# A change to a kernel

A Trainium2 kernel in Tile for eight cores. Each change is traced through the code before it is run; then its result is given, and at the end why.

## The inputs

From the reference program:

~~~python
kernel_name = 'mk_adj_preln_d2_adj_r2_16781a'
_drawn_inputs = setup_float32
def setup_float32(seed: int=0):
    np.random.seed(seed)
    _w = jnp.asarray
    def _rec_inputs():
        import jax
        import jax.numpy as jnp
        _gk = jax.random.key(0)
        x = -0.0002928 + 1 * jax.random.normal(jax.random.fold_in(_gk, 1), (4096, 256), jnp.float32)
        _a = jax.random.bernoulli(jax.random.fold_in(_gk, 2), 0.000976562, (4096, 4096))
        _af = _a.astype(jnp.float32)
        adj = _af
        return (x, adj)
    x, adj = _rec_inputs()
    def _L0_gnn_setup():
        import jax, jax.numpy as jnp
        import numpy as np
        N = 4096
        D_IN = 256
        D_OUT = 256
        NEG_BIG = -9000000000000000.0
        key = jax.random.key(0)
        kx, ka, kw, kb, kn, ke = jax.random.split(key, 6)
        x = jax.random.normal(kx, (N, D_IN), dtype=jnp.float32)
        adj = (jax.random.uniform(ka, (N, N)) > 0.9).astype(jnp.float32)
        stdv = 1.0 / np.sqrt(D_OUT)
        weight = jax.random.uniform(kw, (D_IN, D_OUT), minval=-stdv, maxval=stdv, dtype=jnp.float32)
        bias = jax.random.uniform(kb, (D_OUT,), minval=-stdv, maxval=stdv, dtype=jnp.float32)
        node_w = jax.random.uniform(kn, (D_IN, 1), minval=-1.0, maxval=1.0, dtype=jnp.float32)
        stdv_e = 1.0 / np.sqrt(D_IN)
        edge_w = jax.random.uniform(ke, (D_IN, D_IN), minval=-stdv_e, maxval=stdv_e, dtype=jnp.float32)
        return {'x': x, 'adj': adj, 'weight': weight, 'bias': bias, 'node_w': node_w, 'edge_w': edge_w}
    _L0_gnn_all = _L0_gnn_setup()
    _L0_gnn_in = {k: v for k, v in _L0_gnn_all.items() if k in ('weight', 'bias', 'node_w', 'edge_w')}
    del _L0_gnn_all
    def _L1_gnn_setup():
        import jax, jax.numpy as jnp
        import numpy as np
        N = 4096
        DIN = 256
        DOUT = 256
        key = jax.random.key(0)
        k1, k2, k3 = jax.random.split(key, 3)
        H_in = jax.random.normal(k1, (N, DIN), dtype=jnp.float32)
        u = jax.random.uniform(k2, (N, N), dtype=jnp.float32)
        upper = (u < 0.005).astype(jnp.float32)
        upper = jnp.triu(upper, k=1)
        A = upper + upper.T
        limit = np.sqrt(6.0 / (DIN + DOUT)).astype(np.float32)
        W = jax.random.uniform(k3, (DIN, DOUT), dtype=jnp.float32, minval=-limit, maxval=limit)
        return {'H_in': H_in, 'A': A, 'W': W}
    _L1_gnn_all = _L1_gnn_setup()
    _L1_gnn_in = {k: v for k, v in _L1_gnn_all.items() if k in ('W',)}
    del _L1_gnn_all
    return {'x': x, 'adj': adj, 'L0_gnn_weight': _L0_gnn_in['weight'], 'L0_gnn_bias': _L0_gnn_in['bias'], 'L0_gnn_node_w': _L0_gnn_in['node_w'], 'L0_gnn_edge_w': _L0_gnn_in['edge_w'], 'L1_gnn_W': _L1_gnn_in['W']}
def setup_float32(seed=0):
    import zlib
    import numpy as np
    out = dict(_drawn_inputs(seed))
    spreads = {}
    factors = {'L0_gnn_weight': 8.0, 'L0_gnn_node_w': 8.0, 'L0_gnn_edge_w': 8.0}
    for name, (base, spread) in spreads.items():
        noise = np.random.default_rng([zlib.crc32(name.encode()), seed]).standard_normal(out[name].shape)
        drawn = base * np.exp(spread * noise) if base else spread * noise
        out[name] = jnp.asarray(drawn.astype(out[name].dtype))
    for name, factor in factors.items():
        out[name] = (out[name] * factor).astype(out[name].dtype)
    return out
def setup_inputs():
    return {k: jnp.asarray(v).astype(jnp.bfloat16) for k, v in setup_float32(0).items()}
~~~

## The kernel

This version passes the check below.

~~~python
from contextlib import ExitStack
import concourse.bass as bass
from concourse import mybir
from concourse import masks
F32 = mybir.dt.float32
BF = mybir.dt.bfloat16
ALU = mybir.AluOpType
ACT = mybir.ActivationFunctionType
AX = mybir.AxisListType
RG = [list(range(8))]
NEG = -9000000000000000.0
EPS = 1e-5
R8 = ("core_a", "core_b", "hbm")
def input_shard_spec():
    return {"adj": (R8, None), "x": (R8, None)}
def kernel(tc, ins, outs):
    with ExitStack() as es:
        _body(tc, ins, outs, es)
def _body(tc, ins, outs, es):
    nc = tc.nc
    adj, x = ins["adj"], ins["x"]
    W0, B0 = ins["L0_gnn_weight"], ins["L0_gnn_bias"]
    NW, EW, W1 = ins["L0_gnn_node_w"], ins["L0_gnn_edge_w"], ins["L1_gnn_W"]
    out = outs[0]
    V, S, T, G, SP = nc.vector, nc.scalar, nc.tensor, nc.gpsimd, nc.sync
    sb = es.enter_context(tc.sbuf_pool(name="sb", bufs=1))
    wk = es.enter_context(tc.sbuf_pool(name="wk", bufs=2))
    pse = es.enter_context(tc.psum_pool(name="pe", bufs=2))
    pst = es.enter_context(tc.psum_pool(name="pt", bufs=2))
    pso = es.enter_context(tc.psum_pool(name="po", bufs=1))
    psm = es.enter_context(tc.psum_pool(name="pm", bufs=1))
    es.enter_context(tc.manual_schedule())
    def sync_after(late, early, why):
        tc.add_manual_dep(late.ins, early.ins.name,
                          mybir.DependencyInfo(mybir.DependencyClass.Sync, mybir.DependencyReason.DATA), reason=why)
    xs = sb.tile([128, 4, 256], BF, name="xs")
    xv = x[:, :].rearrange("(t p) d -> p t d", p=128)
    SP.dma_start(out=xs[:, 0:1, :], in_=xv[:, 0:1, :])
    ew = sb.tile([128, 2, 256], BF, name="ew")
    SP.dma_start(out=xs[:, 1:2, :], in_=xv[:, 1:2, :])
    SP.dma_start(out=ew[:], in_=EW[:, :].rearrange("(a p) d -> p a d", p=128))
    SP.dma_start(out=xs[:, 2:4, :], in_=xv[:, 2:4, :])
    adjn = [sb.tile([128, 4096], BF, name=f"adjn{t}") for t in range(4)]
    SP.dma_start(out=adjn[0][:], in_=adj[0:128, :])
    nwb = sb.tile([128, 256], BF, name="nwb")
    bb = sb.tile([128, 256], BF, name="bb")
    w0 = sb.tile([128, 2, 256], BF, name="w0")
    w1 = sb.tile([128, 2, 256], BF, name="w1")
    SP.dma_start(out=nwb[:], in_=NW[:, 0:1].rearrange("d o -> o d").broadcast_to([128, 256]))
    nc.scalar.preload_act_table_set("natural_log_exp_and_others")
    ident = sb.tile([128, 128], BF, name="ident")
    masks.make_identity(nc, ident[:])
    identf = sb.tile([128, 128], F32, name="identf")
    V.tensor_copy(identf[:], ident[:])
    onesf = sb.tile([128, 128], F32, name="onesf")
    V.memset(onesf[:], 1.0)
    epst = sb.tile([128, 1], F32, name="epst")
    V.memset(epst[:], EPS)
    hT = [sb.tile([128, 8, 256], BF, name=f"hT{t}", tag=f"hT{t}") for t in range(4)]
    hN = [sb.tile([128, 8, 256], BF, name=f"hN{t}") for t in range(4)]
    la = sb.tile([128, 8, 4], F32, name="la")
    lg = sb.tile([128, 4], F32, name="lg")
    mv1 = sb.tile([128, 4, 2], F32, name="mv1")
    r1 = sb.tile([128, 4], F32, name="r1")
    b1 = sb.tile([128, 4], F32, name="b1")
    hb = sb.tile([128, 4, 256], BF, name="hb")
    hn = sb.tile([128, 4, 256], BF, name="hn")
    hTo = sb.tile([128, 4, 256], BF, name="hTo")
    qT = sb.tile([128, 2, 512], BF, name="qT")
    mm = sb.tile([128, 2, 256], BF, name="mm")
    et = sb.tile([128, 2, 256], BF, name="et")
    sts = {}
    def stats(t):
        sts[t] = wk.tile([128, 6], F32, name="st")
        V.bn_stats(sts[t][:], xs[:, t, :])
    def aggr(t):
        V.bn_aggr(mv1[:, t, :], sts[t][:])
    def rstd(a, b):
        S.activation(r1[:, a:b], mv1[:, a:b, 1], ACT.Ln, bias=epst[:])
        S.activation(r1[:, a:b], r1[:, a:b], ACT.Exp, scale=-0.5)
    def norm(t):
        V.scalar_tensor_tensor(b1[:, t:t + 1], mv1[:, t, 0:1], -1.0, r1[:, t:t + 1], ALU.mult, ALU.mult)
        V.tensor_scalar(hn[:, t, :], xs[:, t, :], r1[:, t:t + 1], b1[:, t:t + 1], ALU.mult, ALU.add)
    tps = {}
    def transp(t):
        tps[t] = pst.tile([128, 2, 128], BF, name="tp", tag="pt")
        for kh in range(2):
            T.transpose(tps[t][:, kh, :], hn[:, t, kh * 128:(kh + 1) * 128], ident[:])
    evs = {}
    def evac_h(t):
        evs[t] = V.tensor_scalar(hTo[:, t, :], tps[t][:].rearrange("p a b -> p (a b)"), 0.0, None, ALU.max)
    def relu_h(t):
        S.activation(hb[:, t, :], xs[:, t, :], ACT.Relu, bias=b1[:, t:t + 1], scale=r1[:, t:t + 1])
    qps = {}
    def q_mm(a, b):
        qp = psm.tile([128, 2, 128], F32, name="qp", tag="pm")
        n = (b - a) * 128
        for k2 in range(2):
            for kh in range(2):
                T.matmul(qp[:, k2, :n], lhsT=mm[:, kh, k2 * 128:(k2 + 1) * 128],
                         rhs=hTo[:, a:b, kh * 128:(kh + 1) * 128], start=(kh == 0), stop=(kh == 1))
        qps[a] = qp
    def q_ev(a, b):
        (V.tensor_copy if a == 0 else S.copy)(qT[:, :, a * 128:b * 128], qps[a][:, :, :(b - a) * 128])
    cc0 = tc.collective(replica_groups=RG, shared_outs=[d[:] for d in hT + hN] + [la[:]], sems=9)
    cc = cc0.__enter__()
    waits = []
    def send(c, dst, src, sem):
        waits.append((dst, sem, c.remote_dma_broadcast_einops(dst[:], src, remote_sem=sem, repeat="R p f -> S p R f")))
    def settle(c):
        for dst, sem, inc in waits:
            c.wait_inc(sem, inc, acquire=[dst[:]])
        waits.clear()
    wz = sb.tile([128, 512], BF, name="wz")
    V.memset(wz[:], 0.0)
    warm = pse.tile([128, 2, 512], F32, name="warm", tag="e")
    for k in range(6):
        T.matmul(warm[:, k % 2, :], lhsT=wz[:, 0:128], rhs=wz[:], start=True, stop=True)
    stats(0)
    aggr(0)
    rstd(0, 1)
    stats(1)
    norm(0)
    transp(0)
    aggr(1)
    rstd(1, 2)
    stats(2)
    aggr(2)
    evac_h(0)
    send(cc, hT[0], hTo[:, 0, :], cc.sems[0])
    etp = pst.tile([128, 2, 2, 128], BF, name="etp", tag="pt")
    for kh in range(2):
        for nh in range(2):
            T.transpose(etp[:, nh, kh, :], ew[:, kh, nh * 128:(nh + 1) * 128], ident[:])
    S.copy(et[:], etp[:].rearrange("p a b c -> p a (b c)"))
    mp = pse.tile([128, 2, 256], F32, name="mp", tag="e")
    for kh in range(2):
        for nh in range(2):
            T.matmul(mp[:, kh, :], lhsT=et[:, nh, kh * 128:(kh + 1) * 128], rhs=et[:, nh, :], start=(nh == 0), stop=(nh == 1))
    norm(1)
    transp(1)
    stats(3)
    aggr(3)
    S.copy(mm[:], mp[:])
    rstd(2, 4)
    evac_h(1)
    send(cc, hT[1], hTo[:, 1, :], cc.sems[1])
    q_mm(0, 1)
    norm(2)
    transp(2)
    q_ev(0, 1)
    norm(3)
    evac_h(2)
    transp(3)
    send(cc, hT[2], hTo[:, 2, :], cc.sems[2])
    evac_h(3)
    send(cc, hT[3], hTo[:, 3, :], cc.sems[3])
    settle(cc)
    hfs = []
    for t in range(4):
        hfs.append(wk.tile([128, 256], F32, name="hf", bufs=4))
        S.activation(hfs[t][:], xs[:, t, :], ACT.Relu, bias=b1[:, t:t + 1], scale=r1[:, t:t + 1])
    for t in range(4):
        relu_h(t)
    def send_n(t, gate):
        send(cc, hN[t], hb[:, t, :], cc.sems[4 + t])
        sync_after(cc.last_trigger, gate, "hN order")
    def LOGIT(t):
        jk = wk.tile([128, 256], F32, name="jk")
        V.tensor_tensor_reduce(jk[:], hfs[t][:], nwb[:], 1.0, 0.0, ALU.mult, ALU.add, lg[:, t:t + 1])
    adjT = sb.tile([128, 32, 512], BF, name="adjT")
    x1 = sb.tile([128, 4, 256], F32, name="x1")
    gb = sb.tile([128, 4, 256], BF, name="gb")
    dinv = sb.tile([128, 4], F32, name="dinv")
    deg4 = sb.tile([128, 4, 4], F32, name="deg4")
    deg1 = sb.tile([128, 4], F32, name="deg1")
    na = sb.tile([128, 4], F32, name="na")
    gA = [sb.tile([128, 8, 256], BF, name=f"gA{t}") for t in range(4)]
    ngm = sb.tile([128, 1], F32, name="ngm")
    cms = [sb.tile([128, 4], F32, name=f"cm{t}") for t in range(4)]
    nmxs = [sb.tile([128, 1], F32, name=f"nmx{t}") for t in range(4)]
    pss = [sb.tile([128, 4], F32, name=f"ps{t}") for t in range(4)]
    scs = [sb.tile([128, 1], F32, name=f"sc{t}") for t in range(4)]
    xbs = [sb.tile([128, 256], F32, name=f"xb{t}") for t in range(4)]
    def pview(ap, c):
        return ap.rearrange("p (r t q) -> p t r q", r=8, t=4)[:, c]
    def r8(ap):
        return ap.rearrange("p (r q) -> p r q", r=8)
    nms, eps_, ems, pbs, pts, ptts, ops, ups = {}, {}, {}, {}, {}, {}, {}, {}
    def NM(n):
        t, c = divmod(n, 4)
        nms[n] = wk.tile([128, 1024], BF, name="nm", bufs=2)
        V.tensor_scalar(r8(nms[n][:]), pview(adjn[t][:], c), 0.0, NEG, ALU.is_le, ALU.mult)
    last_e = {}
    def E(n):
        t, c = divmod(n, 4)
        ep = eps_[n] = pse.tile([128, 2, 512], F32, name="ep", tag="e")
        for hh in range(2):
            for kh in range(2):
                last_e[n] = T.matmul(ep[:, hh, :], lhsT=qT[:, kh, t * 128:(t + 1) * 128],
                         rhs=hT[c][:, 4 * hh:4 * hh + 4, kh * 128:(kh + 1) * 128], start=(kh == 0), stop=(kh == 1))
    def MSK(n):
        t, c = divmod(n, 4)
        ems[n] = wk.tile([128, 1024], F32, name="em", bufs=6)
        V.tensor_tensor_reduce(ems[n][:], eps_[n][:].rearrange("p a b -> p (a b)"), nms[n][:],
                               1.0, -3.0e38, ALU.add, ALU.max, cms[t][:, c:c + 1])
        if c == 3:
            V.tensor_reduce(nmxs[t][:], cms[t][:], axis=AX.X, op=ALU.max, negate=True)
    def EXP(n):
        t, c = divmod(n, 4)
        pbs[n] = wk.tile([128, 1024], BF, name="pb", bufs=5)
        S.activation(pbs[n][:], ems[n][:], ACT.Exp, bias=nmxs[t][:], accum_out=pss[t][:, c:c + 1])
    def MUL(n):
        t, c = divmod(n, 4)
        (G if c > 0 and t > 0 or c == 3 else V).tensor_tensor(r8(pbs[n][:]), r8(pbs[n][:]), pview(adjn[t][:], c), ALU.mult)
    def PT(n):
        pts[n] = pst.tile([128, 8, 128], BF, name="ptp", tag="pt")
        for r in range(8):
            T.transpose(pts[n][:, r, :], pbs[n][:, r * 128:(r + 1) * 128], ident[:])
    def DPT(n):
        ptts[n] = wk.tile([128, 8, 128], BF, name="ptt", bufs=5)
        SP.dma_start_transpose(out=ptts[n][:], in_=pbs[n][:])
    def EVM(n):
        t, c = divmod(n, 4)
        ptts[n] = wk.tile([128, 8, 128], BF, name="ptt", bufs=5)
        V.tensor_tensor(ptts[n][:], pts[n][:], adjT[:].rearrange("p (r t) i -> p t r i", t=4)[:, c, :, t * 128:(t + 1) * 128], ALU.mult)
    def EV(n, eng):
        ptts[n] = wk.tile([128, 8, 128], BF, name="ptt", bufs=5)
        if eng == 0:
            S.copy(ptts[n][:], pts[n][:])
        else:
            V.tensor_copy(ptts[n][:], pts[n][:])
    def PV(n):
        t, c = divmod(n, 4)
        if c == 0:
            ops[t] = pso.tile([128, 2, 128], F32, name="op")
        for dh in range(2):
            for r in range(8):
                T.matmul(ops[t][:, dh, :], lhsT=hN[c][:, r, dh * 128:(dh + 1) * 128], rhs=ptts[n][:, r, :],
                         start=(c == 0 and r == 0 and dh == 0), stop=(c == 3 and r == 7 and dh == 1))
    def DEG(n):
        t, c = divmod(n, 4)
        dj = wk.tile([128, 1024], BF, name="dj", bufs=1)
        S.activation(dj[:], adjn[t][:, c * 1024:(c + 1) * 1024], ACT.Copy, accum_out=deg4[:, t, c:c + 1])
    def SC(t):
        V.reduce_sum(scs[t][:], pss[t][:], axis=AX.X)
        V.reciprocal(scs[t][:], scs[t][:])
        V.tensor_scalar(scs[t][:], scs[t][:], na[:, t:t + 1], None, ALU.mult)
        V.reduce_sum(deg1[:, t:t + 1], deg4[:, t, :], axis=AX.X)
        V.tensor_scalar(deg1[:, t:t + 1], deg1[:, t:t + 1], 1.0, None, ALU.add)
    def XB(t):
        G.tensor_tensor(xbs[t][:], xs[:, t, :], bb[:], ALU.add)
    ots, mvs, r2s, b2s = {}, {}, {}, {}
    def OEV(t):
        ots[t] = wk.tile([128, 2, 128], BF, name="ot")
        V.tensor_copy(ots[t][:], ops[t][:])
    def U(t):
        ups[t] = psm.tile([128, 256], F32, name="up", tag="pm")
        for dh in range(2):
            T.matmul(ups[t][:], lhsT=ots[t][:, dh, :], rhs=w0[:, dh, :], start=(dh == 0), stop=(dh == 1))
    def X1(t):
        V.scalar_tensor_tensor(x1[:, t, :], ups[t][:], scs[t][:], xbs[t][:], ALU.mult, ALU.add)
        st = wk.tile([128, 6], F32, name="st")
        mvs[t] = wk.tile([128, 2], F32, name="mv2")
        V.bn_stats(st[:], x1[:, t, :])
        V.bn_aggr(mvs[t][:], st[:])
        r2s[t] = wk.tile([128, 1], F32, name="r2")
        V.tensor_scalar(r2s[t][:], mvs[t][:, 1:2], EPS, deg1[:, t:t + 1], ALU.add, ALU.mult)
    def LNR(t):
        S.activation(r2s[t][:], r2s[t][:], ACT.Ln)
        S.activation(r2s[t][:], r2s[t][:], ACT.Exp, scale=-0.5)
    def B2(t):
        b2s[t] = wk.tile([128, 1], F32, name="b2")
        V.scalar_tensor_tensor(b2s[t][:], mvs[t][:, 0:1], -1.0, r2s[t][:], ALU.mult, ALU.mult)
    def GR(t):
        S.activation(gb[:, t, :], x1[:, t, :], ACT.Relu, bias=b2s[t][:], scale=r2s[t][:])
    d1 = SP.dma_start(out=adjn[1][:], in_=adj[128:256, :])
    sync_after(d1, evs[2], "adj1 behind hT")
    NM(0)
    E(0)
    for t in range(4):
        LOGIT(t)
    MSK(0)
    send(cc, la, lg[:], cc.sems[8])
    send_n(0, last_e[0])
    send_n(1, last_e[0])
    NM(1)
    E(1)
    q_mm(1, 2)
    q_ev(1, 2)
    MSK(1)
    DEG(0)
    NM(2)
    E(2)
    d2 = SP.dma_start(out=adjn[2][:], in_=adj[256:384, :])
    sync_after(d2, last_e[1], "adj2 behind hN1")
    send_n(2, last_e[2])
    send_n(3, last_e[2])
    settle(cc)
    cc0.__exit__(None, None, None)
    MSK(2)
    DEG(1)
    NM(3)
    E(3)
    q_mm(2, 3)
    q_ev(2, 3)
    MSK(3)
    DEG(2)
    EXP(0)
    E(4)
    q_mm(3, 4)
    q_ev(3, 4)
    NM(4)
    MSK(4)
    MUL(0)
    DEG(3)
    NM(5)
    SP.dma_start(out=bb[:], in_=B0[:].rearrange("(o d) -> o d", o=1).broadcast_to([128, 256]))
    SP.dma_start(out=w0[:], in_=W0[:, :].rearrange("(a p) d -> p a d", p=128))
    def adjt(c):
        SP.dma_start_transpose(out=adjT[:, c * 8:(c + 1) * 8, :], in_=adj[:, c * 1024:(c + 1) * 1024])
    adjt(0)
    SP.dma_start(out=adjn[3][:], in_=adj[384:512, :])
    SP.dma_start(out=w1[:], in_=W1[:, :].rearrange("(a p) d -> p a d", p=128))
    def NODE0():
        lmx = sb.tile([128, 1], F32, name="lmx")
        V.reduce_max(lmx[:], la[:], axis=AX.XY)
        sm = psm.tile([128, 128], F32, name="smt", tag="pm")
        T.transpose(sm[:1, :], lmx[:], identf[:])
        gm = sb.tile([1, 1], F32, name="gm")
        V.reduce_max(gm[:], sm[:1, :], axis=AX.X)
        smb = psm.tile([128, 1], F32, name="smb", tag="pm")
        T.matmul(smb[:], lhsT=onesf[:1, :], rhs=gm[:], start=True, stop=True)
        V.tensor_scalar(ngm[:], smb[:], -1.0, None, ALU.mult)
    def NODE1():
        le = sb.tile([128, 32], F32, name="le")
        ls = sb.tile([128, 1], F32, name="ls")
        S.activation(le[:], la[:].rearrange("p a b -> p (a b)"), ACT.Exp, bias=ngm[:], accum_out=ls[:])
        S.activation(na[:], lg[:], ACT.Exp, bias=ngm[:])
        ssb = psm.tile([128, 1], F32, name="ssb", tag="pm")
        T.matmul(ssb[:], lhsT=onesf[:], rhs=ls[:], start=True, stop=True)
        rs = sb.tile([128, 1], F32, name="rs")
        V.reciprocal(rs[:], ssb[:])
        V.tensor_scalar(na[:], na[:], rs[:], None, ALU.mult)
    yq = []
    fills = [(t, q, dh, r) for t in range(3) for q in range(4) for dh in range(2) for r in range(8)]
    def l1mm(t, q, dh, r, stop=False):
        T.matmul(yq[q][:, dh, :], lhsT=gA[t][:, r, dh * 128:(dh + 1) * 128], rhs=adjT[:, 4 * r + t, q * 128:(q + 1) * 128],
                 start=(t == 0 and r == 0 and dh == 0), stop=stop)
    def L1(k, lim=3):
        if not yq:
            for i in range(2):
                y = pse.tile([128, 2, 512], F32, name="yp", tag="e")
                yq.extend(y[:, j, 0:256].rearrange("p (a b) -> p a b", a=2) for j in range(2))
        for _ in range(k):
            if not fills or fills[0][0] > lim:
                return
            l1mm(*fills.pop(0))
    def L1own(t):
        for dh in range(2):
            T.matmul(yq[t][:, dh, :], lhsT=gb[:, t, dh * 128:(dh + 1) * 128], rhs=ident[:], start=False, stop=False)
    ccg0 = ccg = None
    def sendg(t):
        send(ccg, gA[t], gb[:, t, :], ccg.sems[t])
        settle(ccg)
    dm = range(0)
    pv_at = {n: n + 1 for n in range(16)}
    end_at = {t: pv_at[4 * t + 3] for t in range(4)}
    for n in range(17):
        if n == 4:
            for t in range(4):
                XB(t)
        if n == 9:
            ccg0 = tc.collective(replica_groups=RG, shared_outs=[g[:] for g in gA], sems=4)
            ccg = ccg0.__enter__()
            sendg(0)
        e0 = [t for t in range(3) if end_at[t] == n]
        e1 = [t for t in range(3) if end_at[t] + 1 == n]
        e2 = [t for t in range(3) if end_at[t] + 2 == n]
        if n + 5 < 16:
            E(n + 5)
        if n == 2:
            NODE0()
        if n == 3:
            NODE1()
        for t in e1:
            U(t)
        if n < 16 and n not in dm:
            PT(n)
        for m in range(16):
            if pv_at[m] == n:
                PV(m)
        if n >= 11:
            L1(16 if n < 13 else 22, 0 if n < 13 else 1)
        for t in e2:
            LNR(t)
        if n + 1 < 16:
            EXP(n + 1)
        if n + 5 < 16:
            MSK(n + 5)
        for t in e0:
            SC(t)
        if n + 6 < 16:
            NM(n + 6)
        if n + 1 < 12:
            MUL(n + 1)
            if n + 1 in dm:
                DPT(n + 1)
            if n == 0:
                for a in range(1, 4):
                    adjt(a)
        for t in e2:
            B2(t)
            GR(t)
            if n >= 9:
                sendg(t)
        if 4 <= n + 4 < 16:
            DEG(n + 4)
        if n < 12:
            EV(n, 0 if n % 4 == 1 or n == 3 else 1)
        elif 12 <= n < 16:
            EVM(n)
        for t in e0:
            OEV(t)
        for t in e1:
            X1(t)
        if n == 15:
            SC(3)
    OEV(3)
    U(3)
    X1(3)
    LNR(3)
    B2(3)
    GR(3)
    send(ccg, gA[3], gb[:, 3, :], ccg.sems[3])
    settle(ccg)
    ccg0.__exit__(None, None, None)
    S.activation(dinv[:], deg1[:], ACT.Ln)
    S.activation(dinv[:], dinv[:], ACT.Exp, scale=-0.5)
    L1(1000)
    for t in range(4):
        L1own(t)
    ob = sb.tile([128, 4, 256], BF, name="ob")
    oA = [sb.tile([128, 8, 256], BF, name=f"oA{t}", tag=f"hT{t}") for t in range(4)]
    cco0 = tc.collective(replica_groups=RG, shared_outs=[o[:] for o in oA], sems=4)
    cco = cco0.__enter__()
    ov = out[:, :].rearrange("(r t p) d -> t p r d", r=8, p=128)
    def fin(q):
        yt = wk.tile([128, 2, 128], BF, name="yt")
        V.tensor_copy(yt[:], yq[q])
        zp = psm.tile([128, 256], F32, name="zp", tag="pm")
        for dh in range(2):
            T.matmul(zp[:], lhsT=yt[:, dh, :], rhs=w1[:, dh, :], start=(dh == 0), stop=(dh == 1))
        z = wk.tile([128, 256], F32, name="z")
        S.activation(z[:], zp[:], ACT.Relu, scale=dinv[:, q:q + 1])
        V.tensor_tensor(ob[:, q, :], z[:], x1[:, q, :], ALU.add)
        send(cco, oA[q], ob[:, q, :], cco.sems[q])
        settle(cco)
        SP.dma_start(out=ov[q], in_=oA[q][:])
    def last(q):
        for dh in range(2):
            for r in range(8):
                l1mm(3, q, dh, r, stop=(dh == 1 and r == 7))
    last(0)
    for q in range(4):
        if q < 3:
            last(q + 1)
        fin(q)
    cco0.__exit__(None, None, None)
~~~

## The check

Each version is built for the chip and then run in the instruction-level simulator with its race detector on. The run must end, and the outputs must be finite and agree with the reference within bounds. A version can fail by a data race, a semaphore race, a deadlock, NaN or inf, wrong values, a read of memory that it has not written, or a refusal by the build. The simulator fills memory that was never written with NaN and refuses most reads of bytes that still belong to an earlier tile. Tile gives a tile its slot at its first write; tiles of one tag take their slots in the order in which the code first writes them, while other ready work may be reordered; a deadlock over slots is found when the kernel is built. The race detector takes semaphore waits and drains, with what follows from them, as order. Queue order serves between TensorE's matmuls and transposes, except in the row-tile case below; on another engine it does not order a compute instruction's write after an earlier compute instruction's read, whatever the distance. It also counts as data races, when nothing orders them, two engines on one PSUM bank and 32-partition quadrant, reads included; two matmuls from different row tiles of one tiling mode into one bank and quadrant; and two Pool instructions in which different Q7 cores both read or both write the same 16 partitions, the cores being counted from each operand's start partition. A wait on an engine's compute instruction covers its earlier compute instructions. Most reads of SBUF or PSUM bytes last written under another tensor's name are refused, padding included.

## Change 1, to the kernel above

~~~diff
--- before.py
+++ after.py
@@ -2,6 +2,8 @@
 import concourse.bass as bass
 from concourse import mybir
 from concourse import masks
+from concourse.libnrt import CoreAddress, get_dma_mask_from_physical
+from concourse.replica_groups import logical_to_physical_core_id
 F32 = mybir.dt.float32
 BF = mybir.dt.bfloat16
 ALU = mybir.AluOpType
@@ -454,8 +456,15 @@
         z = wk.tile([128, 256], F32, name="z")
         S.activation(z[:], zp[:], ACT.Relu, scale=dinv[:, q:q + 1])
         V.tensor_tensor(ob[:, q, :], z[:], x1[:, q, :], ALU.add)
-        send(cco, oA[q], ob[:, q, :], cco.sems[q])
-        settle(cco)
+        for arm in tc.SwitchCoreId([mybir.EngineType.Pool]):
+            node, chip = arm.node_id_4, arm.logical - arm.logical % 8
+            phys = [logical_to_physical_core_id(chip + r, node) for r in range(8)]
+            me, to = arm.logical % 8, CoreAddress.from_physical(phys[0])
+            cco.remote_dma(oA[q][:, me, :], ob[:, q, :], remote_sem=cco.sems[q], pid=to.pnc, routing_id=to.rid,
+                           dma_engine_mask=get_dma_mask_from_physical(phys[me], phys[0]))
+            if me == 0:
+                n_inc = sum(get_dma_mask_from_physical(p, phys[0]).bit_count() for p in phys)
+                cco.wait_inc(cco.sems[q], n_inc, acquire=[oA[q][:]])
         SP.dma_start(out=ov[q], in_=oA[q][:])
     def last(q):
         for dh in range(2):
~~~

### Trace

1. Hunks.
 - Hunk 1 adds the imports `CoreAddress`, `get_dma_mask_from_physical` and `logical_to_physical_core_id`. No buffer is touched.
 - Hunk 2, in `fin(q)`, removes `send(cco, oA[q], ob[:, q, :], cco.sems[q])` and `settle(cco)`. It adds a `tc.SwitchCoreId` over the Pool engine with one `cco.remote_dma` per arm and, in the arm with `me == 0`, one `cco.wait_inc`. It touches `oA[q]` (tag `hT{q}`), `ob[:, q, :]` and `cco.sems[q]`. The line `SP.dma_start(out=ov[q], in_=oA[q][:])` stays, outside the switch.

2. Hunk 1. The names are used only inside `fin`. Whether they exist in those modules cannot be read from the code, and nothing in the diff contradicts it.

3. What the removed pair did. `send` called `remote_dma_broadcast_einops(dst[:], src, ..., repeat="R p f -> S p R f")`. Every sender R wrote its `[128, 256]` block into slot R of `oA[q]` on every receiver S. So each of the eight cores got 8 blocks of 128 x 256 BF, 4 KiB per partition, which is the whole of `oA[q]`. `settle` then made every core wait on `cco.sems[q]` with `acquire=[oA[q][:]]`. The SP store on each core therefore read eight freshly landed blocks.

4. What the new arms do, by hand, for q = 0.
 - Arm `logical % 8 == 0`: `me = 0`, `to = phys[0]`; it writes `ob[:, 0, :]` to `oA[0][:, 0, :]` on core 0 and then waits.
 - Arm 3: `me = 3`, `to = phys[0]`; it writes to `oA[0][:, 3, :]` on core 0 and has no wait.
 - Arm 7: it writes `oA[0][:, 7, :]` on core 0, with no wait.
 The destination is `CoreAddress.from_physical(phys[0])` in every arm. For q = 1, 2 and 3 only the tile, the slice of `ob` and the semaphore index change. Core 0 gets 4 x 8 blocks, and cores 1 to 7 get none.

5. Shapes. `oA[q][:, me, :]` is `[128, 256]` BF and `ob[:, q, :]` is `[128, 256]` BF. `me` runs 0 to 7 within the middle dimension of 8. Both sides are SBUF with 128 partitions and contiguous rows of 512 bytes. No index runs out of bounds.

6. Does core 0's wait count fit? Eight senders write under `cco.sems[q]`, each with the mask `get_dma_mask_from_physical(phys[me], phys[0])`. `n_inc` sums the set bits of the same eight masks. If each engine in the mask posts one increment, the sum is the full count. That matches the Trainium skill on DMA, where each participating engine posts a +1 after its data and only the full count means that everything landed. How `remote_dma` increments is not printed. Each q has its own semaphore, so transfers of different q do not share one. Core 0's count is consistent as far as the lines show.

7. Is the source ready when Pool sends? `V.tensor_tensor(ob[:, q, :], ...)` writes the slice and the `remote_dma` reads it. Tile tracks that read-after-write and supplies the semaphore. Each q uses a separate slice of `ob`, so there is no reuse inside the loop.

8. Can a remote write land on core 0 while its `hT` bytes are still in use? `oA[t]` takes the slot of `hT[t]`. The readers of `hT` are the `E(n)` matmuls, the last being `E(15)` at n = 10. `oA` is declared in `shared_outs` of the collective entered after `L1own`. Senders enter the same collective, whose entry protocol is not printed. That entry guarded the broadcast's writes into the same tiles, and the new writes are a subset of those at the same point. Moreover a sender's `ob` depends on `gA[3]`, which needs every core's `GR(3)`. `GR(3)` follows `PV(15)`, and that in turn follows each core's `E(15)`. So core 0's reads of `hT` precede any arrival through the data itself.

9. Who writes `oA[q]` on cores 1 to 7 before `SP.dma_start(out=ov[q], in_=oA[q][:])`? This store is not under `if me == 0`, and no arm surrounds it; it runs on every core. By step 4 nothing sends to core 3's `oA[0]`, for example. No local instruction writes `oA` either: its only uses are the tile creation, `shared_outs`, the `remote_dma` destination, the acquire and this store.

10. What do those bytes hold then? `oA = [sb.tile(..., name=f"oA{t}", tag=f"hT{t}") ...]` lies in pool `sb` with `bufs=1`, so `oA0` sits in the one slot of `hT0`. Both are `[128, 8, 256]` BF, so they cover exactly the same 4 KiB per partition. On core 3 the slot was last written by the first collective's broadcast into `hT[0]`, through `send(cc, hT[0], hTo[:, 0, :], cc.sems[0])`. The store on core 3 therefore reads bytes last written under the name `hT0`, which the stated check refuses.

11. Could the `acquire` mask this? `acquire=[oA[q][:]]` may tell Tile that `oA[q]` is written and give the tile its slot, so the build can be satisfied. It moves no bytes, however, and at run time only core 0 takes that arm. On core 3 the Pool arm ends with an outgoing DMA, and the store then reads the slot as `hT` left it. Does the exit of `cco0` help? It comes after all four stores in the code and carries no data.

12. Would it be harmless if only core 0's output counted? Even then the read on cores 1 to 7 takes place, as all eight must run for the collectives to complete. A refused read stops the run before any comparison. Were the read permitted, cores 1 to 7 would store relu'd, normalised `hT` values in `out`, which are wrong values.

13. Deadlock? Cores 1 to 7 wait for nothing on `cco.sems`, and core 0 waits on eight sends, none of which depends on core 0's wait for that q. No cycle appears. A core that runs ahead reaches its bad store.

14. Weighing. Core 0's path closes on the lines printed: slices, counts and order agree. On seven cores the unguarded store reads `oA[0]`, which nobody wrote there and whose slot holds `hT[0]`. This is certain on every schedule and first met at q = 0. The wrong values of step 12 could only come after it. A refusal by the build over the new calls is possible but unsupported by any line. The forecast is a refused read of another tile's stale data.

Verdict before the run: it reads memory that it has not written, or goes out of bounds (chance of passing: 7 in 100).

### Result

The version read memory that it had not written, or went out of bounds.

~~~text
concourse.bass_interp.WorkerFailure: Worker process crashed during simulation: 2 (exit code 1), 5 (exit code 1), 8 (exit code 1)
Worker 2 raised RuntimeError: Attempt to read data for sbuf tensor oA0_1316 (id: 190) accessed memory that's potentially conflicting with
- hT0_142 (line 61, id: 20)
(The other workers' errors are in this exception's `raised`, and on stderr.)
~~~

## Why change 1 failed

Another version passed the same check. Against the failing version:

~~~diff
--- before.py
+++ after.py
@@ -443,7 +443,7 @@
     for t in range(4):
         L1own(t)
     ob = sb.tile([128, 4, 256], BF, name="ob")
-    oA = [sb.tile([128, 8, 256], BF, name=f"oA{t}", tag=f"hT{t}") for t in range(4)]
+    oA = hT
     cco0 = tc.collective(replica_groups=RG, shared_outs=[o[:] for o in oA], sems=4)
     cco = cco0.__enter__()
     ov = out[:, :].rearrange("(r t p) d -> t p r d", r=8, p=128)
~~~

The message names `oA0_1316` read over bytes of `hT0_142`. `oA` takes tag `hT{t}` in pool `sb` with `bufs=1`, so `oA0` reuses the bytes of `hT0`. The change sends each block only to `CoreAddress.from_physical(phys[0])`, so just one core of the eight receives `oA[q]`. But `SP.dma_start(out=ov[q], in_=oA[q][:])` stands after the switch and runs on every core. On the other cores nothing has written these bytes as `oA0`; the last writer was the first broadcast, under the name `hT0`, and the read is refused. The deciding rule comes from the stated check and the message. Before the change the `repeat=` broadcast filled all eight slots of `oA[q]` on every core, which protected the same store.

The repair, `oA = hT`, keeps one tensor name, so the read is of bytes written under that name. It only silences the check: on the seven other cores the store still reads old `hT` rows. Since that version passed, their copies apparently do not decide the compared output; the printed code does not show which core's store counts.

On a chip the names do not exist and the store would complete, carrying stale rows on those cores (not run). Whether that harms the result depends on whether each core's `out` is its own or shared, which is not printed.

The trace in hindsight. The forecast was right. Steps 9 and 10 decided it: the store is unguarded, and the slot was last written as `hT0`. Step 12 is false in "cores 1 to 7 would store relu'd, normalised `hT` values in `out`, which are wrong values" so far as it predicts a failed comparison: the passing version stores just such `hT` rows there and meets the bounds. Step 4's "and then waits" and step 13's "Cores 1 to 7 wait for nothing on `cco.sems`" are also false: `wait_inc` only declares the count and holds no engine. The store after the switch waits on every core for the largest count over the arms, and the join makes up that count on cores 1 to 7. So there is no deadlock, as step 13 concluded, and the store there is released although no block has arrived. The other steps stand on the printed code, though step 6 leaned on an unprinted increment rule and step 8 on an unprinted entry protocol. The passing run has the same sends and counts, so it settles the doubts about the imports, the build and core 0's count for the simulator.

To carry over. When a broadcast to all cores becomes a send to one, check every later read of the destination that still runs on all cores, above all where the destination reuses an earlier tile's tag.
